# A change to a kernel

A Trainium2 kernel in Tile. Each change is traced through the code before it is run; then its result is given, and at the end why.

## The inputs

From the reference program:

~~~python
kernel_name = 'mk_hybrid_d1_jaxref_r8_02cb15'
~~~

The reference program's inputs, by name, type and shape:

~~~text
L0_attn_a_x: float32 [2, 1024, 256]
L0_attn_a_w_qkv: float32 [256, 288]
L0_attn_a_b_qkv: float32 [288]
L0_attn_a_w_fc: float32 [256, 256]
L0_attn_a_b_fc: float32 [256]
L0_attn_b_Wq: float32 [256, 256]
L0_attn_b_Wk: float32 [256, 256]
L0_attn_b_Wv: float32 [256, 256]
L0_attn_b_Wo: float32 [256, 256]
L0_ffn_w12: float32 [8, 256, 256]
L0_ffn_w3: float32 [8, 256, 128]
L0_ffn_router_w: float32 [8, 256]
L0_ffn_expert_bias: float32 [8]
L0_ffn_sw1: float32 [1024, 256]
L0_ffn_sw2: float32 [1024, 256]
L0_ffn_sw3: float32 [256, 1024]
~~~

## The kernel

This version passes the check below. Parts that the changes do not touch are left out, as marked.

~~~python
from collections import deque
from contextlib import ExitStack
from functools import partial
import numpy as np
import concourse.bass as bass
import concourse.tile as tile
from concourse import mybir
from concourse.masks import make_identity
from concourse._compat import with_exitstack
F32 = mybir.dt.float32
I32 = mybir.dt.int32
AF = mybir.ActivationFunctionType
ALU = mybir.AluOpType
AX = mybir.AxisListType
P = 128
BATCH, SEQ, E = 2, 1024, 256
H, D = 16, 16
NG = 4
TB = 512
# ... lines 20 to 26 stand in the diff
ENGINES = {
    mybir.EngineType.PE,
    mybir.EngineType.DVE,
    mybir.EngineType.Activation,
    mybir.EngineType.Pool,
    mybir.EngineType.SP,
}
SLOPES = [0.5 ** (h * 8.0 / H) for h in range(1, H + 1)]
@with_exitstack
def tile_block(ctx: ExitStack, tc: tile.TileContext, a: dict, out: bass.AP):
    nc = tc.nc
    const = ctx.enter_context(tc.tile_pool(name="const", bufs=1))
    lnp = ctx.enter_context(tc.tile_pool(name="ln", bufs=3))
    ap = ctx.enter_context(tc.tile_pool(name="attn", bufs=2))
    dp = ctx.enter_context(tc.tile_pool(name="attn_dr", bufs=2, space=bass.MemoryType.DRAM))
    fp = ctx.enter_context(tc.tile_pool(name="ffn", bufs=2))
    pool = ctx.enter_context(tc.tile_pool(name="psum", bufs=1, space=bass.MemoryType.PSUM))
    xs = []
    for tb in range(NTB):
        t = const.tile([P, TB // P, E], F32, tag=f"x{tb}", name=f"x{tb}")
        nc.sync.dma_start(t, a["x"][tb * TB : (tb + 1) * TB, :].rearrange("(t p) d -> p t d", p=P))
        xs.append(t)
# ... lines 49 to 54 left out
    def attention_weights(s, eng):
        w = {}
        for n in ("wk", "wv"):
            src = a[f"{s}_{n}"]
            w[n] = load(f"{s}_{n}", [P, src.shape[0] // P, src.shape[1]], rows(src), eng)
        w["bias"] = load(f"{s}_bias", list(a[f"{s}_bias"].shape), a[f"{s}_bias"], eng)
        return w
    def load_over(w, n, eng):
        src = a[f"{'ab'[w]}_{n}"]
        t = const.tile([P, src.shape[0] // P, src.shape[1]], F32, tag=n, name=f"{'ab'[w]}_{n}")
# ... lines 65 to 72 left out
    w_r = load("router", [P, EC, NX], rows(a["router"]), nc.gpsimd)
    e_bias = load("ebias", [P, NX], a["ebias"].partition_broadcast(P), nc.gpsimd)
# ... lines 75 to 78 left out
    hidden_keys = const.tile([P, TB], F32, tag="hidden", name="hidden")
    nc.gpsimd.memset(hidden_keys, 0.0)
    nc.gpsimd.affine_select(
        out=hidden_keys[:, TB - P : TB],
        in_=hidden_keys[:, TB - P : TB],
        compare_op=ALU.is_ge,
        fill=NEG,
# ... lines 86 to 89 left out
    later_keys = const.tile([P, P], F32, tag="later", name="later")
    nc.gpsimd.memset(later_keys, 0.0)
    nc.gpsimd.affine_select(
        out=later_keys,
        in_=later_keys,
        compare_op=ALU.is_ge,
        fill=NEG,
        base=0,
        pattern=[[1, P]],
        channel_multiplier=-1,
    )
    lower = const.tile([P, NX, NX], F32, tag="lower", name="lower")
    nc.gpsimd.memset(lower, 1.0)
    nc.gpsimd.affine_select(
        out=lower, in_=lower, compare_op=ALU.is_gt, fill=0.0, base=0, pattern=[[1, NX], [-1, NX]], channel_multiplier=0
    )
    before = const.tile([P, P], F32, tag="before", name="before")
    nc.gpsimd.memset(before, 1.0)
    nc.gpsimd.affine_select(
        out=before, in_=before, compare_op=ALU.is_gt, fill=0.0, base=0, pattern=[[1, P]], channel_multiplier=-1
# ... lines 110 to 115 stand in the diff
    nc.gpsimd.iota(row_at, pattern=[[0, 1]], base=0, channel_multiplier=1, allow_small_or_imprecise_dtypes=True)
    sorted_x = [dp.tile([NT * P, E], F32, tag=f"sx{i}", name=f"sx{i}", bufs=1) for i in range(2)]
    sorted_y = [dp.tile([NT * P, E], F32, tag=f"sy{i}", name=f"sy{i}", bufs=1) for i in range(2)]
    zeros = hidden_keys[:, 0:E]
    for t in sorted_x:
        nc.gpsimd.dma_start(t.rearrange("(j p) d -> p j d", p=P), zeros.unsqueeze(1).broadcast_to([P, NT, E]))
    nc.gpsimd.tensor_scalar(w_3, w_3, 0.5, None, ALU.mult)
    ps = [pool.tile([P, 2, 512], F32, tag=f"ps{i}", name=f"ps{i}") for i in range(4)]
    pairs, halves = deque(range(4)), []
    def one():
        if not halves:
            n, _ = two()
            halves.extend([(n, 0), (n, 1)])
        n, j = halves.pop(0)
        return (n, j), ps[n][:, j, :]
    def free_one(at):
        halves.insert(0, at)
        n = at[0]
        if (n, 0) in halves and (n, 1) in halves:
            halves.remove((n, 0))
            halves.remove((n, 1))
            pairs.append(n)
    turns_of = [0] * 4
    def two():
        n = pairs.popleft()
        turns_of[n] += 1
        return n, ps[n]
    def alone(at, ins):
        n, j = at
        own = ins.ins.engine
        key = f"bank{n}_{turns_of[n]}_"
        tc.add_to_no_dep_group(f"{key}{j}_{own}", ins.ins)
        for e in (mybir.EngineType.PE, mybir.EngineType.DVE, mybir.EngineType.Activation):
            if e != own:
                tc.declare_no_dep(ins.ins, group=f"{key}{1 - j}_{e}", reason="another bank of the pair")
    vector = deque()
    queue = deque()
    fill = deque()
    moves = deque()
    later = []
    def after(steps, f):
        later.append([steps, f])
    def chain(*steps):
        def add(i):
            if i < len(steps):
                q, f, *us = steps[i]
                f = partial(run, i, f)
                q.append((us[0], f) if us else f)
        def run(i, f):
            f()
            add(i + 1)
        add(0)
    def layernorm_pieces(s, tb, xh):
        x = xs[tb]
        nt = TB // P
        st = lnp.tile([P, nt, 6], F32, tag="st", name=f"st{s}_{tb}")
        mv = lnp.tile([P, nt, 2], F32, tag="mv", name=f"mv{s}_{tb}")
        rstd = lnp.tile([P, nt], F32, tag="rstd", name=f"rstd{s}_{tb}")
        def stats(t):
            nc.vector.bn_stats(st[:, t, :], x[:, t, :])
            nc.vector.bn_aggr(mv[:, t, :], st[:, t, :])
        ve = lnp.tile([P, nt], F32, tag="ve", name=f"ve{s}_{tb}")
        tmp = lnp.tile([P, nt], F32, tag="tmp", name=f"tmp{s}_{tb}")
        def guess():
            nc.vector.tensor_scalar(ve, mv[:, :, 1], 1e-5, None, ALU.add)
            nc.vector.tensor_scalar(rstd.bitcast(I32), ve.bitcast(I32), 1, None, ALU.arith_shift_right)
            nc.vector.tensor_scalar(
                rstd.bitcast(I32), rstd.bitcast(I32), -1.0, float(0x5F3759DF), ALU.mult, ALU.add
            )
        def newton():
            nc.vector.scalar_tensor_tensor(tmp, ve, -0.5, rstd, ALU.mult, ALU.mult)
            nc.vector.tensor_tensor(tmp, tmp, rstd, ALU.mult)
            nc.vector.scalar_tensor_tensor(rstd, tmp, 1.5, rstd, ALU.add, ALU.mult)
        def apply(t):
            h = lnp.tile([P, E], F32, tag=f"xh{s % 2}", name=f"xh{s}_{tb}_{t}", bufs=8 if s % 2 else 4)
# ... lines 191 to 193 left out
            xh.append(h)
        r = [(0.55, partial(stats, t)) for t in range(nt)] + [(0.5, guess)] + [(0.5, newton)] * 3
        return r + [(0.25, partial(apply, t)) for t in range(nt)]
    xts, xhs, turning = {}, {}, []
    def turn(s, tb, c, xh):
        if c == 0:
            xts[s, tb] = lnp.tile([P, EC, TB], F32, tag=f"xt{s % 2}", name=f"xt{s}_{tb}", bufs=1 + s % 2)
        xt = xts[s, tb]
        n, pt = one()
        for t in range(TB // P):
            alone(n, nc.tensor.transpose(pt[:, t * P : (t + 1) * P], xh[t][:, c * P : (c + 1) * P], ident))
        if c == 0:
            alone(n, nc.vector.tensor_copy(xt[:, c, :], pt))
        else:
            alone(n, nc.scalar.copy(xt[:, c, :], pt))
        free_one(n)
    def normalize(s, tb, then):
        xh = xhs[s, tb] = []
        def turns():
            todo = [partial(turn, s, tb, c, xh) for c in range(EC)] + [then]
            if s % 2:
                queue.extend(todo)
            else:
                turning.append(((s // 2, tb, 0), todo))
        vector.extend(layernorm_pieces(s, tb, xh) + [(0.0, turns)])
    LAG = 10
    units = [(w, tb, g4) for w in range(2) for tb in range(NTB) for g4 in range(NG)]
    qs, ks, vs, maxima = {}, {}, {}, {}
    def multi_query(w):
        return w == 0
    def key_tile(w, tb, g4):
        return ks[w, tb, 0 if multi_query(w) else g4]
    def queries(w, tb, g4):
        n, pq = one()
        for c in range(EC):
            alone(n, nc.tensor.matmul(
                pq,
                ws[w]["wq"][:, c, g4 * P : (g4 + 1) * P],
                xts[2 * w, tb][:, c, :],
                start=(c == 0),
                stop=(c == EC - 1),
            ))
        at = g4 if multi_query(w) else g4 * 2 + tb % 2
        q = ap.tile([P, TB], F32, tag="q", name=f"q{w}{tb}{g4}", bufs=5)
        qs[w, tb, g4] = q
        alone(n, nc.scalar.activation(q, pq, AF.Identity, bias=ws[w]["bias"][:, at : at + 1], scale=D**-0.5))
        free_one(n)
    def keys(w, tb, g4):
        n, pk = one()
        for c in range(EC):
            alone(n, nc.tensor.matmul(
# ... lines 245 to 250 left out
        k = ap.tile([P, TB], F32, tag="k", name=f"k{w}{tb}{g4}", bufs=8)
        ks[w, tb, g4] = k
        nb = ws[w]["bias"].shape[1]
        alone(n, nc.scalar.activation(k, pk, AF.Identity, bias=ws[w]["bias"][:, nb - 1 : nb]))
        free_one(n)
        if not multi_query(w):
            cols = slice(tb % 2 * TB, (tb % 2 + 1) * TB)
            for j, r in enumerate((R_LO, R_HI)):
                nc.gpsimd.dma_start(k[r:P:32, :], a["ramp"][j, cols].partition_broadcast(4))
    def values(w, tb, k0, vb, nh):
        nk = TB // P
        if k0 == 0:
            v = ap.tile([P, nk, nh, D + 1], F32, tag=f"v{w}", name=f"v{w}{tb}", bufs=3)
# ... lines 264 to 268 left out
        for i in range(vb):
            kt = k0 + i
            for c in range(EC):
                alone(n, nc.tensor.matmul(
# ... lines 273 to 278 left out
        if multi_query(w):
            alone(n, nc.vector.tensor_tensor(
                v[:, :, 0, 0:D], pv[:, :, 0, :], bv.unsqueeze(1).broadcast_to([P, nk, D]), ALU.add
            ))
        else:
            alone(n, nc.vector.tensor_copy(v[:, k0 : k0 + vb, :, 0:D], pv))
        free_one(n)
    def pieces(w, tb, g4):
        r = [partial(queries, w, tb, g4)]
        if not multi_query(w) or g4 == 0:
            r.append(partial(keys, w, tb, g4))
        if g4 == 0:
            nh = 1 if multi_query(w) else H
            vb = min(TB // P, TB // (nh * D))
            r += [partial(values, w, tb, k0, vb, nh) for k0 in range(0, TB // P, vb)]
# ... lines 294 to 300 left out
    def max_scores(n, t, ck, pr):
        w, tb, g4 = units[n]
        if t == ck == pr == 0:
            maxima[n] = (
                ap.tile([P, NG, TB // P], F32, tag="nm", name=f"nm{n}", bufs=3),
                ap.tile([P, NG, TB // P], F32, tag="mx", name=f"mx{n}", bufs=3),
            )
        wd = (t + 1) * P if ck == tb % 2 else TB
        return heads(pr, qs[w, tb, g4], t * P, key_tile(w, tb - tb % 2 + ck, g4), 0, wd)
    def max_read(n, t, ck, pr, ns, pair):
        w, tb, g4 = units[n]
        nm, mx = maxima[n]
        if ck == tb % 2:
            wd = (t + 1) * P
            for j in range(2):
                h = 2 * pr + j
                junk = ap.tile([P, TB], F32, tag="junk", name=f"junk{n}_{t}_{h}", bufs=1)
                nc.vector.tensor_tensor_reduce(
                    junk[:, 0:wd],
                    pair[:, j, 0:wd],
                    hidden_keys[:, TB - wd : TB],
                    -1.0,
                    -NEG,
                    ALU.add,
                    ALU.min,
                    nm[:, h, t : t + 1],
                )
# ... lines 328 to 336 stand in the diff
        row = ap.tile([NG * 4, P], F32, tag="row", name=f"row{n}", bufs=1)
        alone(bank, nc.scalar.copy(row, pm))
        free_one(bank)
        nc.sync.dma_start(qs[w, tb, g4][R_SHIFT:P:32, :].rearrange("p (t i) -> p t i", i=P), row)
    def first_query(n, kb):
        return max(0, kb - 4 * (units[n][1] % 2)) * P
    def exp_scores(n, kb, pr):
        w, tb, g4 = units[n]
        k = key_tile(w, tb - tb % 2 + kb // 4, g4)
        return heads(pr, k, kb % 4 * P, qs[w, tb, g4], first_query(n, kb), TB)
    def exp_read(n, kb, pr, ns, pair, e):
        w, tb, g4 = units[n]
        c0 = first_query(n, kb)
        diagonal = kb >= 4 * (tb % 2)
        for j in range(2):
            if diagonal and not multi_query(w) and SLOPES[g4 * 4 + 2 * pr + j] * P > 80:
                blk = pair[:, j, c0 : c0 + P]
                nc.vector.tensor_tensor(blk, blk, later_keys, ALU.add)
        nc.scalar.activation(e[:, 2 * pr : 2 * pr + 2, c0:TB], pair[:, :, c0:TB], AF.Exp)
        pairs.append(ns)
        if diagonal:
            blk = e[:, 2 * pr : 2 * pr + 2, c0 : c0 + P]
            nc.gpsimd.affine_select(
# ... lines 360 to 362 left out
                fill=0.0,
# ... lines 364 to 368 left out
    def weigh(n, k0, es):
        w, tb, g4 = units[n]
        v = vs[w, tb - tb % 2 + k0 // 4]
        bank, av = one()
        for i, e in enumerate(es):
            c0 = first_query(n, k0 + i)
            for g in range(4):
                alone(bank, nc.tensor.matmul(
                    av[g * 32 : g * 32 + D + 1, c0:TB],
                    v[:, i, 0 if multi_query(w) else g4 * 4 + g, :],
                    e[:, g, c0:TB],
# ... lines 380 to 382 left out
        if k0 == 0:
            u = ap.tile([P, TB], F32, tag="u", name=f"u{n}", bufs=2)
            alone(bank, nc.scalar.copy(u, av))
            parts[n] = u
        else:
            u = parts[n]
            alone(bank, nc.vector.tensor_tensor(u, u, av, ALU.add))
        free_one(bank)
        if k0 == 4 * (tb % 2):
            gather(n, parts.pop(n))
    outs, done = {}, {}
    def gather(n, u):
        w, tb, g4 = units[n]
        if g4 % 2 == 0:
            outs[w, tb] = (
                ap.tile([P, TB], F32, tag="uc", name=f"uc{n}", bufs=3),
                ap.tile([P, TB], F32, tag="rb", name=f"rb{n}", bufs=2),
            )
        uc, rb = outs[w, tb]
        den = ap.tile([P, 16], F32, tag="den", name=f"den{n}", bufs=2)
# ... lines 403 to 407 left out
        after(2, partial(divide, n, den, uc, rb))
    def divide(n, den, uc, rb):
        w, tb, g4 = units[n]
        nc.vector.reciprocal(den, den)
        row = dp.tile([4, TB], F32, tag="dr", name=f"dr{n}", bufs=2)
# ... lines 413 to 416 left out
        if g4 % 2 == 1:
            after(2, partial(multiply, n, uc, rb))
    def multiply(n, uc, rb):
        w, tb, g4 = units[n]
        nc.gpsimd.tensor_tensor(uc, uc, rb, ALU.mult)
        done.setdefault((w, tb), []).append(uc)
        if g4 == NG - 1:
            for t in range(0, TB // P, 2):
                queue.append(partial(project, w, tb, t))
            queue.append(partial(start_ffn, w, tb))
            if (w, tb) == (0, NTB - 1):
                queue.append(partial(load_over, 1, "wo", nc.sync))
    def project(w, tb, t0):
        n, po = one()
        po = po.rearrange("p (k d) -> p k d", k=2)
        for k in range(2):
            for g in range(2):
                alone(n, nc.tensor.matmul(
                    po[:, k, :],
                    done[w, tb][g][:, (t0 + k) * P : (t0 + k + 1) * P],
                    ws[w]["wo"][:, g, :],
                    start=(g == 0),
                    stop=(g == 1),
                ))
# ... lines 441 to 456 stand in the diff
        def small(x, shape):
            return fp.tile(shape, F32, tag=x, name=f"{x}{n}", bufs=1)
        sg, sel, rank, top = (small(x, [P, nt, NX]) for x in ("sg", "sel", "rank", "top"))
        tot = small("tot", [P, nt])
        full = [P, nt, NX, NX]
        gt, eq = small("gt", full), small("eq", full)
        other = sel.unsqueeze(2).broadcast_to(full)
        own = sel.unsqueeze(3).broadcast_to(full)
        def scores():
            bank, pr = one()
            pr = pr[:, 0 : nt * NX].rearrange("p (t e) -> p t e", e=NX)
            for t in range(nt):
                for c in range(EC):
                    mm = nc.tensor.matmul(
                        pr[:, t, :], xt[:, c, t * P : (t + 1) * P], w_r[:, c, :], start=(c == 0), stop=(c == EC - 1)
                    )
                    alone(bank, mm)
            alone(bank, nc.scalar.activation(sg, pr, AF.Tanh, scale=0.5))
            free_one(bank)
        def selection():
            nc.vector.tensor_scalar(sg, sg, 0.5, 0.5, ALU.mult, ALU.add)
            nc.vector.tensor_tensor(sel, sg, e_bias.unsqueeze(1).broadcast_to([P, nt, NX]), ALU.add)
# ... lines 479 to 482 left out
        def equal_before():
            nc.vector.tensor_tensor(eq, eq, lower.unsqueeze(1).broadcast_to(full), ALU.mult)
        def ranks():
            nc.vector.tensor_tensor(gt, gt, eq, ALU.add)
            nc.vector.tensor_reduce(rank, gt, AX.X, ALU.add)
        def best():
            nc.vector.tensor_scalar(m0, rank, 0.5, None, ALU.is_lt)
            nc.vector.tensor_scalar(m1, rank, 1.0, None, ALU.is_equal)
            nc.vector.scalar_tensor_tensor(top, rank, 1.5, sg, ALU.is_lt, ALU.mult)
        def shares():
            nc.vector.tensor_reduce(tot, top, AX.X, ALU.add)
            nc.vector.tensor_scalar(tot, tot, 1e-9, None, ALU.add)
            nc.vector.reciprocal(tot, tot)
            nc.vector.scalar_tensor_tensor(
                cw, top, 0.5, tot.unsqueeze(2).broadcast_to([P, nt, NX]), ALU.mult, ALU.mult
            )
        def chosen():
            then()
            vector.append((0.7, shares))
        v = [(selection, 0.35), (better, 0.45), (equal, 0.45), (equal_before, 0.45), (ranks, 0.9), (best, 0.55)]
        chain((queue, scores), *[(vector, x, us) for x, us in v], (vector, chosen, 0.0))
    counts = [const.tile([P, 2 - i, 4 + SEQ // P, NX], F32, tag=f"counts{i}", name=f"counts{i}") for i in range(2)]
# ... lines 505 to 511 stand in the diff
        both, at = small("both", [P, nt, NX]), small("at", [P, nt, NX])
        tiles, first, end = (small(x, [P, NX]) for x in ("tiles", "first", "end"))
        tiles_i = end.bitcast(I32)
        part = small("part", [P, NX, NX])
        mine = small("gt", [P, 2, nt, NX])
        row = small("row", [P, 2, nt])
        past, expert = small("eq", [P, NT, NX]), small("expert", [P, NT])
        pos = fp.tile([P, 2, nt], I32, tag="pos", name=f"pos{f}", bufs=2)
        share = fp.tile([P, 2, nt], F32, tag="share", name=f"share{f}", bufs=2)
        wrow = fp.tile([P, NT], I32, tag="wrow", name=f"wrow{f}", bufs=2)
        placed[f] = pos, share, wrow
        a0, a1 = counts
        def either():
            nc.vector.tensor_tensor(both, picked[:, 0, :, :], picked[:, 1, :, :], ALU.add)
        def counting():
            bank, pc = one()
            pc = pc[:, 0 : 2 * nt * NX]
            for k, lhs in enumerate((ones, before)):
                mm = nc.tensor.matmul(
                    pc[:, k * nt * NX : (k + 1) * nt * NX],
                    lhs,
                    both.rearrange("p t e -> p (t e)"),
                    start=True,
# ... lines 535 to 552 stand in the diff
            nc.vector.scalar_tensor_tensor(
                at, first.unsqueeze(1).broadcast_to([P, nt, NX]), float(P), at, ALU.mult, ALU.add
            )
        def pick(what, to):
            nc.vector.tensor_tensor(mine, picked, what.unsqueeze(1).broadcast_to([P, 2, nt, NX]), ALU.mult)
            nc.vector.tensor_reduce(to, mine, AX.X, ALU.add)
# ... lines 559 to 570 stand in the diff
        def weights():
# ... lines 572 to 578 stand in the diff
    def by_row(ap):
# ... lines 580 to 592 stand in the diff
    def load_block(i):
        if i < len(blocks):
            w = fp.tile([P, EC, 2 * P], F32, tag="w12", name=f"w{i}", bufs=3)
            nc.sync.dma_start(w, a["w12"][i % NS])
            loaded[i] = w
    hs = {}
    def gate(i):
        ln, tb, c = blocks[i]
        load_block(i + 2)
        bank, pg = one()
        for k in range(EC):
            mm = nc.tensor.matmul(pg, loaded[i][:, k, 0:P], xts[ln, tb][:, k, :], start=(k == 0), stop=(k == EC - 1))
            alone(bank, mm)
        h = fp.tile([P, TB], F32, tag="h", name=f"h{i}", bufs=5)
        alone(bank, nc.scalar.activation(h, pg, AF.Tanh, scale=0.5))
        alone(bank, nc.vector.scalar_tensor_tensor(h, h, 1.0, pg, ALU.add, ALU.mult))
        free_one(bank)
        hs[i] = h
    def linear(i):
        ln, tb, c = blocks[i]
        w = loaded.pop(i)
        bank, pl = one()
        for k in range(EC):
            mm = nc.tensor.matmul(pl, w[:, k, P : 2 * P], xts[ln, tb][:, k, :], start=(k == 0), stop=(k == EC - 1))
            alone(bank, mm)
        alone(bank, nc.vector.tensor_tensor(hs[i], hs[i], pl, ALU.mult))
        free_one(bank)
    def shared_out(i0, t0):
        ln, tb, c0 = blocks[i0]
        bank, po = one()
        po = po.rearrange("p (k d) -> p k d", k=2)
        for k in range(2):
            cols = slice((t0 + k) * P, (t0 + k + 1) * P)
            for i in range(4):
                alone(bank, nc.tensor.matmul(po[:, k, :], hs[i0 + i][:, cols], w_3[:, c0 + i, :], start=(i == 0), stop=(i == 3)))
        x = xs[tb][:, t0 : t0 + 2, :]
# ... lines 629 to 644 stand in the diff
            nc.sync.dma_start(
                xr[:, 0:n, :], sorted_x[f % 2][j0 : j0 + n * P, :].rearrange("(k p) d -> p k d", p=P)
# ... lines 647 to 656 stand in the diff
            for c in range(EC):
                alone(bank, nc.tensor.transpose(pt[:, c, k, :], xr[:, k, c * P : (c + 1) * P], ident))
        xt = fp.tile([P, EC, 2, P], F32, tag="xst", name=f"xst{f}_{g}", bufs=2)
        alone(bank, nc.vector.tensor_copy(xt[:, :, 0:n, :], pt[:, :, 0:n, :]))
        free_one(bank)
# ... lines 662 to 671 stand in the diff
                    cols = slice(c * E + j * P, c * E + (j + 1) * P)
                    mm = nc.tensor.matmul(
                        gu[:, j, k, :], w[:, cols], xt[:, c, k, :], start=(c == 0), stop=(c == EC - 1)
                    )
                    alone(bank, mm)
        h = fp.tile([P, 2, P], F32, tag="ht", name=f"ht{f}_{g}", bufs=2)
        alone(bank, nc.scalar.activation(h[:, 0:n, :], gu[:, 0, 0:n, :], AF.Tanh, scale=0.5))
        alone(
            bank,
            nc.vector.scalar_tensor_tensor(h[:, 0:n, :], h[:, 0:n, :], 1.0, gu[:, 0, 0:n, :], ALU.add, ALU.mult),
        )
        alone(bank, nc.vector.tensor_tensor(h[:, 0:n, :], h[:, 0:n, :], gu[:, 1, 0:n, :], ALU.mult))
        free_one(bank)
# ... lines 685 to 694 stand in the diff
        alone(bank, nc.scalar.copy(y[:, 0:n, :], py[:, 0:n, :]))
        free_one(bank)
        j0 = 2 * g * P
        nc.sync.dma_start(
            sorted_y[f % 2][j0 : j0 + n * P, :].rearrange("(k p) d -> p k d", p=P), y[:, 0:n, :]
        )
    def collect(f, t):
        pos = placed[f][0]
        for k in range(2):
            y = fp.tile([P, E], F32, tag="yg", name=f"yg{f}_{t}_{k}", bufs=4)
            nc.gpsimd.indirect_dma_start(y, None, sorted_y[f % 2], by_row(pos[:, k, t : t + 1]))
# ... lines 706 to 717 stand in the diff
        if done_parts[ln, tb] == 2:
            if ln == 1:
                normalize(2, tb, partial(ready.add, (1, tb)))
# ... lines 721 to 732 stand in the diff
    def next_ffn():
# ... lines 734 to 740 stand in the diff
        i0 = ((ln // 2) * NTB + tb) * NS
        r, late = [], []
        for c in range(c0, c0 + 4):
            r += [(1.7, partial(gate, i0 + c)), (1.7, partial(linear, i0 + c))]
        return r, [(3.4, partial(shared_out, i0 + c0, t)) for t in range(0, TB // P, 2)]
    def shared_end(ln, tb):
# ... lines 747 to 765 stand in the diff
    rest = {}
    def begin_routed(f):
        for g in range(2):
            fetch_weights(f, g)
# ... lines 770 to 794 stand in the diff
    max_steps, exp_steps = [], []
    for n, (w, tb, g4) in enumerate(units):
        max_steps += [(n, t, ck) for t in range(TB // P) for ck in range(tb % 2 + 1)]
        exp_steps += [(n, kb) for kb in range(4 * (tb % 2) + 4)]
    def prepare(n):
        queue.extend(pieces(*units[n]))
# ... lines 801 to 808 stand in the diff
        load_block(1)
        normalize(0, 0, partial(added_bias, 0))
        while vector:
            vector.popleft()[1]()
        asked, normed = 0, 1
        ending, es = None, []
        im = ix = i = 0
        credit = spare = 0.0
        total = len(max_steps)
        while ix < total or later or queue or vector or fill or waiting or moves:
            m = x = None
            if im < total and max_steps[im][0] in prepared:
                m = max_steps[im]
                im += 1
            lag = im - ix > LAG or im == total or not m
            if ix < im and lag and ended.get(exp_steps[ix][0], i) <= i - 2:
                x = exp_steps[ix]
                ix += 1
            got = [(max_scores(*m, half) if m else None, exp_scores(*x, 1 - half) if x else None) for half in range(2)]
            if x:
                es.append(ap.tile([P, 4, TB], F32, tag="e", name=f"e{ix}", bufs=4))
            for half in range(2):
                if x:
# ... lines 832 to 875 stand in the diff
            for y in later:
                y[0] -= 1
            i += 1
        assert not es and len(pairs) == 4
def _heads_cols(w):
    r = np.zeros((w.shape[0], H, 32), np.float32)
    r[:, :, :D] = w.reshape(w.shape[0], H, D)
    return r.reshape(w.shape[0], H * 32)
def _arrays(i):
    i = {k: np.asarray(v) for k, v in i.items()}
    a = {}
    a["x"] = i["L0_attn_a_x"].reshape(BATCH * SEQ, E)
    w, bias = i["L0_attn_a_w_qkv"], i["L0_attn_a_b_qkv"]
    a["a_wq"] = _heads_cols(w[:, :E])
    wk = np.zeros((E, 4, 32), np.float32)
    wk[:, :, :D] = w[:, None, E : E + D]
# ... lines 892 to 900 left out
    key = one.copy()
# ... lines 902 to 912 left out
    pos = np.arange(SEQ)
    a["ramp"] = np.stack([pos - TB // 2, pos - TB - TB // 2]).astype(np.float32)
# ... lines 915 to 921 left out
    w = gated(i["L0_ffn_w12"][:, :HR], i["L0_ffn_w12"][:, HR:]).reshape(NX, P, 2 * E)
    a["w_e"] = np.concatenate([w, i["L0_ffn_w3"].transpose(0, 2, 1)], 2).reshape(NX * P, 3 * E)
    return {k: np.ascontiguousarray(v) for k, v in a.items()}
def kernel(**inputs):
# ... lines 926 to 932 left out
    out = nc.dram_tensor("out_0_dram", (BATCH * SEQ, E), F32, kind="ExternalOutput").ap()
# ... lines 934 to 936 left out
    return r.results[0]["out_0_dram"].reshape(BATCH, SEQ, E)
~~~

## The check

Each version is built for the chip and then run in the instruction-level simulator with its race detector on. The run must end, and the outputs must be finite and agree with the reference within bounds. A version can fail by a data race, a semaphore race, a deadlock, NaN or inf, wrong values, a read of memory that it has not written, or a refusal by the build. The simulator fills memory that was never written with NaN and refuses most reads of bytes that still belong to an earlier tile. Tile gives a tile its slot at its first write; tiles of one tag take their slots in the order in which the code first writes them, while other ready work may be reordered; a deadlock over slots is found when the kernel is built. The race detector takes semaphore waits and drains, with what follows from them, as order. Queue order serves between TensorE's matmuls and transposes, except in the row-tile case below; on another engine it does not order a compute instruction's write after an earlier compute instruction's read, whatever the distance. It also counts as data races, when nothing orders them, two engines on one PSUM bank and 32-partition quadrant, reads included; two matmuls from different row tiles of one tiling mode into one bank and quadrant; and two Pool instructions in which different Q7 cores both read or both write the same 16 partitions, the cores being counted from each operand's start partition. A wait on an engine's compute instruction covers its earlier compute instructions. Most reads of SBUF or PSUM bytes last written under another tensor's name are refused, padding included.

## Change 1, to the kernel above

~~~diff
--- before.py
+++ after.py
@@ -20,7 +20,8 @@
 NTB = BATCH * SEQ // TB
 NX, HS, HR = 8, 1024, 128
 NS = HS // 128
-NT = 2 * SEQ // 128 + NX - 1
+SORTED = [(1, (0,)), (1, (1,)), (1, (2, 3)), (3, (0, 1)), (3, (2,)), (3, (3,))]
+TILES = [2 * len(tbs) * TB // 128 + NX - 1 for _, tbs in SORTED]
 EC = E // P
 NEG = -1e30
 R_SHIFT, R_LO, R_HI = 16, 17, 18
@@ -110,6 +111,7 @@
     )
     ones = const.tile([P, P], F32, tag="ones", name="ones")
     nc.gpsimd.memset(ones, 1.0)
+    NT = max(TILES)
     tile_at = const.tile([P, NT], F32, tag="tile_at", name="tile_at")
     nc.gpsimd.iota(tile_at, pattern=[[1, NT]], base=0, channel_multiplier=0, allow_small_or_imprecise_dtypes=True)
     row_at = const.tile([P, 1], F32, tag="row_at", name="row_at")
@@ -328,9 +330,13 @@
         else:
             nc.vector.tensor_reduce(mx[:, 2 * pr : 2 * pr + 2, t], pair, AX.X, ALU.max, negate=True)
         pairs.append(ns)
-    def max_end(n):
+    def max_join(n):
+        nm, mx = maxima[n]
+        if units[n][1] % 2 == 1:
+            nc.vector.tensor_tensor(nm, nm, mx, ALU.min)
+    def max_turn(n):
         w, tb, g4 = units[n]
-        nm, mx = maxima.pop(n)
+        nm, _ = maxima.pop(n)
         bank, pm = one()
         pm = pm[0 : NG * 4, 0:P]
         alone(bank, nc.tensor.transpose(pm, nm.rearrange("p h t -> p (h t)"), ident))
@@ -441,16 +447,22 @@
         x = xs[tb][:, t0 : t0 + 2, :]
         alone(n, nc.vector.tensor_tensor(x, x, po, ALU.add))
         free_one(n)
-    picks, placed, scattered = {}, {}, set()
+    picks, placed, scattered, collected = {}, {}, set(), set()
+    def sorting(ln, tb):
+        return next(f for f, (l, tbs) in enumerate(SORTED) if l == ln and tb in tbs)
+    def token_tile(f, t):
+        return SORTED[f][1][t * P // TB], t % (TB // P)
     def routing(ln, tb, then):
         xt = xts[ln, tb]
         nt = TB // P
         n = f"{ln}_{tb}"
-        f, t0 = (ln // 2) * BATCH + tb // 2, tb % 2 * nt
+        f = sorting(ln, tb)
+        tbs = SORTED[f][1]
+        t0 = tbs.index(tb) * nt
         if t0 == 0:
             picks[f] = (
-                fp.tile([P, 2, 2 * nt, NX], F32, tag="picked", name=f"picked{f}", bufs=1),
-                fp.tile([P, 2 * nt, NX], F32, tag="cw", name=f"cw{f}", bufs=1),
+                fp.tile([P, 2, len(tbs) * nt, NX], F32, tag="picked", name=f"picked{f}", bufs=1),
+                fp.tile([P, len(tbs) * nt, NX], F32, tag="cw", name=f"cw{f}", bufs=1),
             )
         m0, m1 = (picks[f][0][:, k, t0 : t0 + nt, :] for k in range(2))
         cw = picks[f][1][:, t0 : t0 + nt, :]
@@ -505,7 +517,7 @@
     for t in counts:
         nc.gpsimd.memset(t, 0.0)
     def places(f):
-        nt = SEQ // P
+        nt, NT = len(SORTED[f][1]) * TB // P, TILES[f]
         picked, cw = picks.pop(f)
         def small(x, shape):
             return fp.tile(shape, F32, tag=x, name=f"{x}{f}", bufs=1)
@@ -535,18 +547,18 @@
                     stop=True,
                 )
                 alone(bank, mm)
-            alone(bank, nc.scalar.copy(a0[:, :, 4:, :], pc.rearrange("p (k t e) -> p k t e", k=2, e=NX)))
+            alone(bank, nc.scalar.copy(a0[:, :, 4 : 4 + nt, :], pc.rearrange("p (k t e) -> p k t e", k=2, e=NX)))
             free_one(bank)
         def along():
             x, y = a0[:, 0, :, :], a1[:, 0, :, :]
-            nc.vector.tensor_tensor(y[:, 4:, :], x[:, 4:, :], x[:, 3:-1, :], ALU.add)
-            nc.vector.tensor_tensor(x[:, 4:, :], y[:, 4:, :], y[:, 2:-2, :], ALU.add)
-            nc.vector.tensor_tensor(y[:, 4:, :], x[:, 4:, :], x[:, 0:-4, :], ALU.add)
+            for d in (1, 2, 4):
+                nc.vector.tensor_tensor(y[:, 4 : 4 + nt, :], x[:, 4 : 4 + nt, :], x[:, 4 - d : 4 - d + nt, :], ALU.add)
+                x, y = y, x
         def tiling():
             nc.vector.tensor_scalar(tiles_i, a1[:, 0, 3 + nt, :], float(P - 1), None, ALU.add)
             nc.vector.tensor_scalar(tiles_i, tiles_i, 7, None, ALU.arith_shift_right)
             nc.vector.tensor_copy(tiles, tiles_i)
-            nc.vector.tensor_tensor(at, a1[:, 0, 3 : 3 + nt, :], a0[:, 1, 4:, :], ALU.add)
+            nc.vector.tensor_tensor(at, a1[:, 0, 3 : 3 + nt, :], a0[:, 1, 4 : 4 + nt, :], ALU.add)
         def starts():
             nc.vector.tensor_tensor(part, lower, tiles.unsqueeze(1).broadcast_to([P, NX, NX]), ALU.mult)
             nc.vector.tensor_reduce(first, part, AX.X, ALU.add)
@@ -559,12 +571,12 @@
         def rows_known():
             nc.vector.tensor_copy(pos, row)
             for t in range(nt):
-                moves.append(partial(scatter, f, t))
+                moves.append((2, partial(scatter, f, t)))
         def passed():
             nc.vector.tensor_tensor(end, first, tiles, ALU.add)
             nc.vector.tensor_tensor(
                 past,
-                tile_at.unsqueeze(2).broadcast_to([P, NT, NX]),
+                tile_at[:, 0:NT].unsqueeze(2).broadcast_to([P, NT, NX]),
                 end.unsqueeze(1).broadcast_to([P, NT, NX]),
                 ALU.is_ge,
             )
@@ -572,7 +584,7 @@
             nc.vector.tensor_reduce(expert, past, AX.X, ALU.add)
             nc.vector.tensor_scalar(expert, expert, float(NX - 1), float(P), ALU.min, ALU.mult)
             nc.vector.tensor_scalar(wrow, expert, row_at[:, 0:1], None, ALU.add)
-            moves.append(partial(begin_routed, f))
+            moves.append((4, partial(begin_routed, f)))
         v = [(along, 0.65), (tiling, 0.7), (starts, 0.65), (partial(pick, at, row), 0.6), (rows_known, 0.2)]
         v += [(passed, 0.55), (weights, 0.6), (partial(pick, cw, share), 0.6)]
         chain((vector, either, 0.2), (queue, counting), *[(vector, x, us) for x, us in v])
@@ -580,13 +592,14 @@
         return bass.IndirectOffsetOnAxis(ap, 0)
     def scatter(f, t):
         pos = placed[f][0]
-        h = xhs[(f // BATCH) * 2 + 1, f % BATCH * 2 + t // 4][t % 4]
+        tb, i = token_tile(f, t)
+        h = xhs[SORTED[f][0], tb][i]
         for k in range(2):
             d = nc.gpsimd.indirect_dma_start(sorted_x[f % 2], by_row(pos[:, k, t : t + 1]), h, None)
             tc.declare_no_dep(d.ins, group=f"scatter{f}", reason="rows of one writer each")
             tc.add_to_no_dep_group(f"scatter{f}", d.ins)
             nc.gpsimd.nop()
-        if t == SEQ // P - 1:
+        if t == len(SORTED[f][1]) * TB // P - 1:
             scattered.add(f)
     blocks = [(ln, tb, c) for ln in (1, 3) for tb in range(NTB) for c in range(NS)]
     loaded = {}
@@ -629,16 +642,16 @@
         alone(bank, nc.vector.tensor_tensor(x, x, po, ALU.add))
         free_one(bank)
     turned, tile_w, tile_h = {}, {}, {}
-    def group(g):
-        return range(2 * g, min(2 * g + 2, NT))
+    def group(f, g):
+        return range(2 * g, min(2 * g + 2, TILES[f]))
     def fetch_weights(f, g):
         wrow = placed[f][2]
-        for j in group(g):
+        for j in group(f, g):
             w = fp.tile([P, 3 * E], F32, tag="wt", name=f"wt{f}_{j}", bufs=4)
             nc.gpsimd.indirect_dma_start(w, None, a["w_e"], by_row(wrow[:, j : j + 1]))
             tile_w[f, j] = w
     def fetch_tokens(f, g):
-        n = len(group(g))
+        n = len(group(f, g))
         if n:
             xr = fp.tile([P, 2, E], F32, tag="xr", name=f"xr{f}_{g}", bufs=2)
             j0 = 2 * g * P
@@ -647,10 +660,10 @@
             )
             turned[f, g] = xr
     def turn_tiles(f, g):
-        if 2 * g >= NT:
+        if 2 * g >= TILES[f]:
             return
         xr = turned[f, g]
-        n = len(group(g))
+        n = len(group(f, g))
         bank, pt = one()
         pt = pt.rearrange("p (c k i) -> p c k i", c=EC, k=2)
         for k in range(n):
@@ -662,10 +675,10 @@
         turned[f, g] = xt
     def hidden_tiles(f, g):
         xt = turned.pop((f, g))
-        n = len(group(g))
+        n = len(group(f, g))
         bank, gu = one()
         gu = gu.rearrange("p (j k i) -> p j k i", j=2, k=2)
-        for k, i in enumerate(group(g)):
+        for k, i in enumerate(group(f, g)):
             w = tile_w[f, i]
             for j in range(2):
                 for c in range(EC):
@@ -685,10 +698,10 @@
         tile_h[f, g] = h
     def out_tiles(f, g):
         h = tile_h.pop((f, g))
-        n = len(group(g))
+        n = len(group(f, g))
         bank, py = one()
         py = py.rearrange("p (k d) -> p k d", k=2)
-        for k, i in enumerate(group(g)):
+        for k, i in enumerate(group(f, g)):
             w = tile_w.pop((f, i))
             alone(bank, nc.tensor.matmul(py[:, k, :], h[:, k, :], w[:, 2 * E : 3 * E], start=True, stop=True))
         y = fp.tile([P, 2, E], F32, tag="yt", name=f"yt{f}_{g}", bufs=2)
@@ -706,12 +719,12 @@
             back[f, t, k] = y
     def combine(f, t):
         share = placed[f][1]
-        tb = f % BATCH * 2 + t // 4
-        x = xs[tb][:, t % 4, :]
+        tb, i = token_tile(f, t)
+        x = xs[tb][:, i, :]
         for k in range(2):
             nc.vector.scalar_tensor_tensor(x, back.pop((f, t, k)), share[:, k, t : t + 1], x, ALU.mult, ALU.add)
-        if t % 4 == 3:
-            part_done((f // BATCH) * 2 + 1, tb)
+        if i == TB // P - 1:
+            part_done(SORTED[f][0], tb)
     back, done_parts = {}, {}
     def part_done(ln, tb):
         done_parts[ln, tb] = done_parts.get((ln, tb), 0) + 1
@@ -721,12 +734,13 @@
             else:
                 nc.sync.dma_start(out[tb * TB : (tb + 1) * TB, :].rearrange("(t p) d -> p t d", p=P), xs[tb])
     def collect_all(f):
-        nt = SEQ // P
+        nt = len(SORTED[f][1]) * TB // P
         for t in range(nt):
-            moves.append(partial(collect, f, t))
+            moves.append((2, partial(collect, f, t)))
             if t:
-                moves.append(partial(combine, f, t - 1))
-        moves.append(partial(combine, f, nt - 1))
+                moves.append((0, partial(combine, f, t - 1)))
+        moves.append((0, partial(combine, f, nt - 1)))
+        moves.append((0, partial(collected.add, f)))
     ready, waiting, shared_done = set(), [], set()
     def start_ffn(w, tb):
         waiting.append((2 * w + 1, tb))
@@ -734,7 +748,8 @@
         if waiting:
             ln, tb = waiting[0]
             n = (ln // 2) * NTB + tb
-            if n < 2 or (n - 2 in shared_done and n // 2 - 1 in scattered and not rest):
+            f = sorting(ln, tb)
+            if not rest and (n < 2 or n - 2 in shared_done) and (f < 2 or f - 2 in collected):
                 waiting.pop(0)
                 normalize(ln, tb, partial(ffn, ln, tb))
     def shared_pieces(ln, tb, c0):
@@ -747,19 +762,16 @@
         shared_done.add((ln // 2) * NTB + tb)
         part_done(ln, tb)
     def ffn(ln, tb):
-        f = (ln // 2) * BATCH + tb // 2
-        if tb % 2 == 0:
-            routing(ln, tb, lambda: None)
-        else:
-            routing(ln, tb, partial(places, f))
+        f = sorting(ln, tb)
+        last = tb == SORTED[f][1][-1]
+        routing(ln, tb, partial(places, f) if last else lambda: None)
         h0, y0 = shared_pieces(ln, tb, 0)
         h1, y1 = shared_pieces(ln, tb, 4)
         y1.append((0.0, partial(shared_end, ln, tb)))
-        if tb % 2 == 0:
+        if f < len(SORTED) - 1:
             fill.extend(h0 + h1[:2] + y0 + h1[2:] + y1)
-        elif f < 2 * BATCH - 1:
-            fill.extend(h0 + h1[:2] + y0 + h1[2:] + y1)
-            rest[f] = deque()
+            if last:
+                rest[f] = deque()
         else:
             fill.extend(h0 + h1[:2] + y0)
             rest[f] = deque(h1[2:] + y1)
@@ -770,25 +782,22 @@
             fetch_tokens(f, g)
         after(3, partial(routed, f, rest.pop(f)))
     def routed(f, between):
-        def hide(g):
-            turn_tiles(f, g + 1)
-            fetch_tokens(f, g + 2)
-            hidden_tiles(f, g)
-        def both(g):
-            if g:
-                put(g - 1)
-            hide(g)
-        def put(g):
-            out_tiles(f, g)
-            fetch_weights(f, g + 2)
+        ng = (TILES[f] + 1) // 2
+        def step(g):
+            if g > 0:
+                out_tiles(f, g - 1)
+                fetch_weights(f, g + 1)
+            if g < ng:
+                turn_tiles(f, g + 1)
+                fetch_tokens(f, g + 2)
+                hidden_tiles(f, g)
         fill.append((0.5, partial(turn_tiles, f, 0)))
-        for g in range((NT + 1) // 2):
-            fill.append((3.0, partial(both, g)))
+        for g in range(ng + 1):
+            fill.append((3.0 if g < ng else 0.9, partial(step, g)))
             if between:
                 fill.append(between.popleft())
-        fill.append((0.9, partial(put, (NT + 1) // 2 - 1)))
         fill.extend(between)
-        fill.append((0.0, partial(after, 2, partial(collect_all, f))))
+        fill.append((0.0, partial(after, 1, partial(collect_all, f))))
     def added_bias(tb):
         nc.gpsimd.tensor_tensor(xs[tb], xs[tb], bo.unsqueeze(1).broadcast_to([P, TB // P, E]), ALU.add)
         ready.add((0, tb))
@@ -801,8 +810,9 @@
         if units[n] == (0, NTB - 1, NG - 1):
             queue.append(partial(load_over, 1, "wq", nc.sync))
         queue.append(partial(prepared.add, n))
-    RATE = 1.6
-    VECTOR = 0.8
+    RATE, SPREAD = 1.7, 20
+    VECTOR = 0.6
+    MOVES = 3
     prepared, ended = set(), {}
     with tc.manual_schedule(engines=ENGINES):
         load_block(0)
@@ -832,44 +842,47 @@
                     exp_read(*x, 1 - half, *got[half][1], es[-1])
                 if m:
                     max_read(*m, half, *got[half][0])
-            if m and units[m[0]][1] % 2 and (im == total or max_steps[im][0] != m[0]):
-                nc.vector.tensor_tensor(*maxima[m[0]][:1], *maxima[m[0]], ALU.min)
+            unit_ends = m and (im == total or max_steps[im][0] != m[0])
+            if unit_ends:
+                max_join(m[0])
+            cur = max_steps[im - 1][0] if im else -1
+            busy = 1 if m or x else 4
             for half in range(2):
                 if turning and asked < len(units) and turning[0][0] == units[asked]:
                     queue.extend(turning.pop(0)[1])
-                cur = max_steps[im - 1][0] if im else -1
                 if asked < len(units) and asked <= cur + 1 and units[asked][:2] in ready:
                     prepare(asked)
                     asked += 1
                 if normed < NTB and cur >= 0 and units[cur][:2] == (0, normed - 1):
                     normalize(0, normed, partial(added_bias, normed))
                     normed += 1
-                for _ in range(1 if m or x else 4):
-                    spare = min(spare + VECTOR, 2 * VECTOR)
-                    while vector and spare > 0:
-                        us, f = vector.popleft()
-                        f()
-                        spare -= us
+                spare = min(spare + busy * VECTOR, 2 * busy * VECTOR)
+                while vector and spare > 0:
+                    us, f = vector.popleft()
+                    f()
+                    spare -= us
+                for _ in range(busy):
                     if queue:
                         queue.popleft()()
-                for _ in range(2 if m or x else 8):
-                    if moves:
-                        moves.popleft()()
-                credit = min(credit + RATE, 2 * RATE)
-                while fill and credit > 0:
-                    cost, f = fill.popleft()
-                    f()
-                    credit -= cost
-                if half == 1 and ending is not None:
-                    max_end(ending)
-                    ended[ending] = i
-                    ending = None
                 next_ffn()
+            room = busy * MOVES
+            while moves and room > 0:
+                n, f = moves.popleft()
+                f()
+                room -= n
+            rate = min(max(sum(us for us, _ in fill) / SPREAD, RATE), 2 * RATE)
+            credit = min(credit + rate, 2 * rate)
+            while fill and credit > 0:
+                us, f = fill.popleft()
+                f()
+                credit -= us
+            if ending is not None:
+                max_turn(ending)
+                ended[ending] = i
+            ending = m[0] if unit_ends else None
             if x and x[1] % 4 == 3:
                 weigh(x[0], x[1] - 3, es)
                 es = []
-            if m and (im == total or max_steps[im][0] != m[0]):
-                ending = m[0]
             for y in [y for y in later if y[0] <= 0]:
                 later.remove(y)
                 y[1]()
~~~

### Trace

1. Hunks in order.
 - `SORTED`/`TILES` replace `NT`; a local `NT = max(TILES)` sizes `tile_at`, `sorted_x`, `sorted_y`.
 - `max_end` becomes `max_turn`, and the inline `ALU.min` of the loop becomes `max_join`.
 - `routing`, `places`, `scatter`, `combine`, `collect_all` index by sorting f; tags `picked`, `cw`, `pos`, `share`, `wrow`, `eq`, `gt`.
 - `along`/`tiling` slice `counts` by nt.
 - `moves` entries become (cost, f).
 - `group(f, g)` bounds the tiles; `step(g)` merges `both`, `put`, `hide`; tags `wt` (4), `xr` (2).
 - `next_ffn` gets a new gate; `rest` is set for each sorting.
 - Loop: vector, moves and fill budgets change; fill is paid once per iteration; `max_turn` follows the halves.

2. Sizes. Sortings 0, 1, 4, 5 hold 512 tokens: 2*512/128 + 7 = 15 tiles. Sortings 2, 3 hold 1024: 23. The maximum is 23, the old NT, so the DRAM buffers keep their size. The local `nt, NT` in `places` gives `past` [P, 15 or 23, 8], matching `tile_at[:, 0:NT]`.

3. Does `along` still scan correctly? For nt=4: d=1 gives a1[4:8] = a0[4:8] + a0[3:7]; d=2 gives a0[4:8] = a1[4:8] + a1[2:6]; d=4 gives a1[4:8] = a0[4:8] + a0[0:4]. Rows 0..3 remain zero from the memset. The result lands in a1 and `a1[:, 0, 3 + nt, :]` reads row 7. For nt=8 the slices are 3:11, 2:10, 0:8, as before. Stale rows 8..11 are not read for nt=4.

4. Can `picked1` (bufs=1) be first written before `picked0` is fully read? `weights` puts `begin_routed` into `moves`, then `chain` puts `pick(cw, share)` into `vector`. Only `rest.pop(f)` in `begin_routed` opens `if not rest`, and the next layernorm goes behind that pick in the FIFO. For `pos`, `share`, `wrow` (bufs=2), `f - 2 in collected` closes reuse.

5. Rows gathered from `sorted_y`: used positions lie in tiles below TILES[f], and `out_tiles` writes every tile of `group(f, g)`. Tiles 15..22 of an early sorting are unwritten, but no index names them. `yg` (4): collect 0, collect 1, combine 0, collect 2 keeps at most four alive.

6. `max_turn` pops `maxima` one iteration after `max_join`; units last at least 4 steps, so `ending` is never overwritten unread. `ended[...] <= i - 2` still precedes the exp steps. Banks are returned before `one()`. Values agree.

7. `step` alone: step 0 turns group 1, fetches tokens 2, does hidden 0. Step g does out g-1 and then fetches weights g+1. With ng=8, group 7 (tile 14) is fetched in step 6; step 7 fetches an empty group; step 8 only outputs group 7. Within one sorting, at most four `wt` are alive. It closes.

8. Two sortings together: can `begin_routed(f + 1)` run while `routed(f)` still has steps in `fill`? `begin_routed` calls `for g in range(2): fetch_weights(f, g)`, four `wt` tiles with bufs=4. The gate tests `not rest`, `n - 2 in shared_done`, `f - 2 in collected`; none speaks of the routed steps of f-1. `rest[f-1]` is popped when those steps have not even been put into `fill`. Only timing keeps them apart.

9. The consequence if they overlap: first-write order would be wt4_a..wt4_d, wt5_0..wt5_3, then a later wt4 tile. That wt4 tile needs a slot of wt5_0..3, released by `out_tiles(5, ...)`. Those matmuls stand in `fill`, hence on TensorE, behind the `hidden_tiles(4, ...)` that reads the missing wt4 tile. That is a cycle over slots, seen at build. `xr` with 2 buffers has the same form.

10. Early pairs. A unit takes 4 steps for even tb, 8 for odd, so FFN starts S0 (tb 0) and S1 (tb 1) lie about 32 iterations apart. Vector pays 2*0.6 = 1.2 us an iteration. Layernorm costs 5.2 us, about 5 iterations, turns 1.5, selection and places about 8 us or 7, scatters 2: `begin_routed` at about S+15, `routed` at S+18. Shared work is 16*1.7 + 4*3.4 = 40.8 us, entered at S+6. At max(sum/20, 1.7) about 21 us go by S+18; roughly 20 remain, and the 25.4 us of routed work queue behind. Step 6 begins after 20 + 0.5 + 18 us more: about S+38. `begin_routed(1)` comes at S1+15 = S0+47. It clears by about nine iterations.

11. Sorting 2 starts counting at tb 3, 48 iterations after tb 1: clear. Sorting 3's last block also comes 48 after; with two blocks queued the rate rises to 3.4: clear. Sorting 4 waits for attention on tb 2, itself waiting on `collected` of 2; clear too.

12. Sorting 5 against 4. Start S4 follows the last exp step Y of layer-two tb 2 by about 6 iterations; S5 follows the last step X = Y + 32 by 5 (weigh, `after(2)`, `after(2)`, queue). So S5 is about S4 + 31. After X both m and x are None and `busy` is 4: vector pays 4.8 us an iteration, the queue 8 entries, `room` is 12.

13. The chain after S5: layernorm almost wholly in S5's second half (spare capped at 4.8); turns, `ffn` and scores in S5+1; selection and `counting` by its end; places in S5+2. Four scatters cost 8 of the 12 room, so `begin_routed(5)` can run in S5+2 or a little later: about S4 + 33 to 36.

14. Fill is not sped by `busy`: `rate = min(max(sum(...) / SPREAD, RATE), 2 * RATE)`. From S4+6 to S4+33 it pays about 48 us, plus up to 4 of saved credit and 3 of overshoot: about 54. Step 6 of routed(4) begins after 40.8 + 0.5 + 18 = 59. Around step 4 or 5 is reached, so wt4_14 would be requested after wt5_0..3. `collected` for 3 should be met by then and does not delay S5. The shortfall is two or three iterations.

15. Weighing. Values, scan, indices and scratch reuse close. The one open place is `begin_routed(5)` overtaking the last fetches of sorting 4, found as a slot deadlock at build. The arithmetic leans toward the overlap with a thin margin; a somewhat later tail would let the version pass. The forecast is a deadlock.

Verdict before the run: it deadlocks (chance of passing: 45 in 100).

### Result

The version deadlocked.

~~~text
DeadlockException: Deadlock detected!
Tile wt3_22_8873 (needed by I-8876, InstDMACopy from kernel.py::651) is waiting for a slot of tag 'wt' of pool 'ffn' (bufs=4); all of that tag's slots are held by wt4_0_8848, wt4_1_8852, wt4_2_8858, wt4_3_8862.
If the tiles on a line above must be live at the same time, raise bufs= for their tag or give some of them another tag.
  line 947, in kernel: with tile.TileContext(nc) as tc:
~~~

## Trying a fix

The message names sortings 3 and 4: `wt3_22` waits while `wt4_0` to `wt4_3` hold all four slots. Steps 8 and 9 found this mechanism, but step 11 cleared this pair. `TILES[3]` is 23, so `ng` is 12 and tile 22 is fetched in step 10. `begin_routed(4)` was emitted first. The next output of sorting 4 could free a slot only behind the sorting 3 steps in `fill`, one of which reads `wt3_22`. The change set this off with six sortings and the gate `if not rest`: `rest[3]` is popped before `routed(3)` even fills `fill`. A repair must make each first fetch follow the last step of the sorting before. Holding back `begin_routed` does that for `wt` and `xr` alike and leaves shared work running; a stricter `next_ffn` gate would hold that too.

~~~diff
--- before.py
+++ after.py
@@ -776,6 +776,9 @@
             fill.extend(h0 + h1[:2] + y0)
             rest[f] = deque(h1[2:] + y1)
-    rest = {}
+    rest, stepped = {}, set()
     def begin_routed(f):
+        if f and f - 1 not in stepped:
+            after(1, partial(begin_routed, f))
+            return
         for g in range(2):
             fetch_weights(f, g)
@@ -792,4 +795,6 @@
                 fetch_tokens(f, g + 2)
                 hidden_tiles(f, g)
+            else:
+                stepped.add(f)
         fill.append((0.5, partial(turn_tiles, f, 0)))
         for g in range(ng + 1):
~~~

Step `ng` runs after every weight fetch, token fetch and output of its sorting, so the next four `wt` and two `xr` tiles find their releases already in the code. The retry lives in `later`, which keeps the loop alive, while `fill` advances without `moves`. No tile is added. `rest[f]` stays set longer and may delay the following FFN. The remaining risk is another slot cycle or race that the build stopped short of showing; a pass is likelier. Chance of passing: 82 in 100.

The patched version passed the check.

The run confirms that the guard removes the slot deadlock and that nothing it hid fails the check; the patched version was not run on a chip. The patch cures the fault for the check. The guard releases `begin_routed` at step `ng`, two steps after the last weight fetch, so the overlap of a sorting's first fetches with the last steps of the one before is given up. Neither hunk was tested alone. Two sentences of the try need correction. The gate tested `not rest` before the change too, so that term did not set the fault off; the shorter sortings did. And "must make each first fetch follow the last step" is stricter than the message asks: it shows only that, with `bufs=4` and one tag, the four fetches of sorting 4 must not all come before the request for `wt3_22`. No run tries an earlier release.

## Why change 1 failed

The rule is that tiles of one tag take their slots in code order, so a batch that fills a tag must come after the last request of the batch before it, unless its own tiles can be released without waiting for the work that needs that request. Tile's slot rule and the build's message agree on this. The kernel before the change had no such test either: one sorting per two blocks kept the batches apart, by pacing alone.

On a chip. The build stops while the instructions are being ordered, so no program exists and nothing reaches a chip.

The trace in hindsight. The mechanism is right, the pair is wrong: steps 8 and 9 find the missing guard and the slot cycle, but the trace blames sorting 5 over 4, where the message shows 4 over 3.

Step 11 is false in "clear too" for sorting 4. Its block follows tb 1 by only 4 units of 4 steps, 16, and sorting 3's last weight fetch stands 0.5 + 10*3.0 = 30.5 us into its routed work; `collected` of 2 says nothing of sorting 3. Step 15 is false in "The one open place is `begin_routed(5)`", and so in "a somewhat later tail would let the version pass": sorting 4 over 3 stops the build whatever the tail does. Step 14 is false in "Step 6 of routed(4) begins after 40.8 + 0.5 + 18 = 59": the message shows that step 10 of sorting 3 had not run when `begin_routed(4)` ran, so at least 3.0 + 3.0 + 0.9 = 6.9 us of sorting 3 stood in `fill` ahead of `routed(4)` as well.

The tile counts 15 and 23 and the sums 5.2, 40.8 and 25.4 recount. Steps 10 to 14 estimate pacing; no run shows whether 5 would overtake 4 without the guard. The patched version's guard excludes that too.

To carry over. When a change starts work batches more often over one shared tile tag, look for a test that the previous batch has made its last request, and check every adjacent pair, first the longest batch followed by the shortest interval.
